# A change to a kernel

A Trainium2 kernel in Tile. Each change is traced through the code before it is run; then its result is given, and at the end why.

## The inputs

From the reference program:

~~~python
kernel_name = 'mk_conv_preact_d4_conv_nhwc192_a2f46e'
~~~

The reference program's inputs, by name, type and shape:

~~~text
x: float32 [8, 56, 56, 192]
L0_conv_p_w: float32 [576, 192]
L0_conv_p_b: float32 [576]
L0_conv_q_w: float32 [576, 192]
L0_conv_q_b: float32 [576]
L0_conv_v_w: float32 [576, 192]
L0_conv_v_b: float32 [576]
L0_conv_o_w: float32 [192, 576]
L0_conv_o_b: float32 [192]
L0_conv_slope: float32 [1, 576]
L0_conv_t1_w0: float32 [32, 1]
L0_conv_t1_b0: float32 [32]
L0_conv_t1_ws: float32 [3, 32, 32]
L0_conv_t1_bs: float32 [3, 32]
L0_conv_t1_wo: float32 [576, 32]
L0_conv_t1_bo: float32 [576]
L0_conv_t2_w0: float32 [32, 1]
L0_conv_t2_b0: float32 [32]
L0_conv_t2_ws: float32 [3, 32, 32]
L0_conv_t2_bs: float32 [3, 32]
L0_conv_t2_wo: float32 [576, 32]
L0_conv_t2_bo: float32 [576]
L1_conv_Wv: float32 [192, 192]
L1_conv_Wa: float32 [192, 486]
L1_conv_ba: float32 [486]
L1_conv_Wp: float32 [192, 192]
L1_conv_bp: float32 [192]
L2_conv_W_uv: float32 [192, 896]
L2_conv_b_uv: float32 [896]
L2_conv_gq_g: float32 [128]
L2_conv_gq_b: float32 [128]
L2_conv_gk_g: float32 [128]
L2_conv_gk_b: float32 [128]
L2_conv_lq_g: float32 [128]
L2_conv_lq_b: float32 [128]
L2_conv_lk_g: float32 [128]
L2_conv_lk_b: float32 [128]
L2_conv_rel_bias: float32 [225]
L2_conv_W_proj: float32 [384, 192]
L2_conv_b_proj: float32 [192]
L3_conv_A: float32 [192, 192]
L3_conv_Bv: float32 [192]
L3_conv_Cv: float32 [192]
L3_conv_Dv: float32 [192]
L3_conv_res_scale: float32 [1]
~~~

## The kernel

This version passes the check below. Parts that the changes do not touch are left out, as marked.

~~~python
from contextlib import ExitStack
import numpy as np
import concourse.bass as bass
import concourse.tile as tile
from concourse import mybir
F32 = mybir.dt.float32
AF = mybir.ActivationFunctionType
ALU = mybir.AluOpType
AX = mybir.AxisListType
PSUM = bass.MemoryType.PSUM
DRAM = bass.MemoryType.DRAM
C = 192
CP = 96
H = 56
HW = H * H
EPS = 1e-5
class Ctx:
    def __init__(self, tc):
        self.tc, self.nc, self.n = tc, tc.nc, 0
    def tile(self, pool, shape, tag, bufs=None):
        self.n += 1
        kw = {} if bufs is None else {"bufs": bufs}
        return pool.tile(list(shape), F32, tag=tag, name=f"{tag}_{self.n}", **kw)
def dma_queue(nc, i):
    return (nc.sync, nc.scalar)[i % 2]
class GroupNorm:
    def __init__(self, cx, es, gmat):
        self.cx = cx
        nc = cx.nc
        pool = es.enter_context(cx.tc.tile_pool(name="gn_c", bufs=1))
        self.g = cx.tile(pool, [CP, CP], "gmat")
        nc.sync.dma_start(self.g, gmat)
        self.eps = cx.tile(pool, [CP, 1], "eps")
        nc.vector.memset(self.eps, EPS)
        self.small = es.enter_context(cx.tc.tile_pool(name="gn_s", bufs=2))
    def __call__(self, xt, psum, tag="gn"):
        cx, nc = self.cx, self.cx.nc
        rstd = cx.tile(self.small, [CP, 2], "rstd")
        nbias = cx.tile(self.small, [CP, 2], "nbias")
        st = cx.tile(self.small, [CP, 2, 7, 6], "st")
        mv = cx.tile(self.small, [CP, 2, 2], "mv")
        for k in range(2):
            for j in range(7):
                nc.vector.bn_stats(st[:, k, j, :], xt[:, k, j * 448 : (j + 1) * 448])
            nc.vector.bn_aggr(mv[:, k, :], st[:, k, :, :].rearrange("p a b -> p (a b)"))
        mean = cx.tile(self.small, [CP, 2], "mean")
        nc.vector.tensor_copy(mean, mv[:, :, 0])
        gm = cx.tile(psum, [CP, 2], tag)
        nc.tensor.matmul(gm, self.g, mean, start=True, stop=True)
        gms = cx.tile(self.small, [CP, 2], "gms")
        nc.vector.tensor_copy(gms, gm)
        dev = cx.tile(self.small, [CP, 2], "dev")
        nc.vector.tensor_tensor(dev, mean, gms, ALU.subtract)
        nc.vector.tensor_tensor(dev, dev, dev, ALU.mult)
        nc.vector.tensor_tensor(dev, dev, mv[:, :, 1], ALU.add)
        gv = cx.tile(psum, [CP, 2], tag)
        nc.tensor.matmul(gv, self.g, dev, start=True, stop=True)
        sd = cx.tile(self.small, [CP, 2], "sd")
        nc.scalar.activation(sd, gv, AF.Sqrt, bias=self.eps)
        nc.vector.reciprocal(rstd, sd)
        nc.vector.scalar_tensor_tensor(nbias, gms, -1.0, rstd, ALU.mult, ALU.mult)
# ... lines 62 to 261 stand in the diff
    v[111] = 0.0
# ... lines 263 to 280 stand in the diff
            f"{t}_w0": i[f"{p}{t}_w0"].reshape(32, 1),
            f"{t}_b0": i[f"{p}{t}_b0"].reshape(32, 1),
# ... lines 283 to 289 stand in the diff
    return bass.AP(ap.tensor, ap.offset, [list(ap.ap[0]), *(list(d) for d in dims)])
def layer1(cx, xin, xout, w, consts):
    tc, nc = cx.tc, cx.nc
    B = len(xin)
    HD, KK, HEADS = 32, 9, 6
    N = 28
    NX = 14
    NG = 8
    NT, NR = 7, 4
    TW = NR * N
    NP = NX * KK
    W1 = H + 1
    HK = HEADS * KK
    scale = 0.25 * HD ** (-0.5)
    with ExitStack() as es:
        gn = GroupNorm(cx, es, consts["gmat"])
        cp = es.enter_context(tc.tile_pool(name="l1c", bufs=1))
        dp = es.enter_context(tc.tile_pool(name="l1d", bufs=3, space=DRAM))
        wv = cx.tile(cp, [CP, 2, C], "wv")
        nc.sync.dma_start(wv, w["Wv"].rearrange("(k p) c -> p k c", p=CP))
        wa = cx.tile(cp, [CP + 1, 2, KK * HK], "wa")
        nc.scalar.dma_start(wa[0:CP], w["Wa"].rearrange("(k p) c -> p k c", p=CP))
        nc.scalar.dma_start(wa[CP : CP + 1, 0], w["ba"])
        wp = cx.tile(cp, [CP, 2, C], "wp")
        nc.sync.dma_start(wp, w["Wp"].rearrange("(k p) c -> p k c", p=CP))
        bp = cx.tile(cp, [CP, 2], "bp")
        nc.scalar.dma_start(bp, w["bp"])
        xcs = [cx.tile(cp, [CP, 2, 2 * NR, N, KK], f"xc{i}") for i in range(2)]
        for xc in xcs:
            nc.vector.memset(xc[:, :, :, 0, :], 0.0)
        pools = [cx.tile(cp, [CP + 1, 2, 2 * NR, N], f"pool{i}") for i in range(2)]
        for pool4 in pools:
            nc.vector.memset(pool4[CP : CP + 1, 0], 4.0)
        bds = [cx.tile(cp, [NP, NG, NX, HK], f"bd{i}") for i in range(2)]
        for bd in bds:
            nc.gpsimd.memset(bd, 0.0)
        xp = es.enter_context(tc.tile_pool(name="l1x", bufs=2))
        wk = es.enter_context(tc.tile_pool(name="l1w", bufs=2))
        ps = es.enter_context(tc.tile_pool(name="l1p", bufs=2, space=PSUM))
        def load(b):
            xt = cx.tile(xp, [CP, 2, HW], "xt")
            for k in range(2):
                nc.sync.dma_start(xt[:, k], xin[b][:, k])
            return xt
        def patches(c):
            b, t0, nt, _ = chunks[c]
            xc, pool4 = xcs[c % 2], pools[c % 2]
            xt, (rstd, nbias) = xts[b], norms[b]
            y0, ny = NR * t0, NR * nt
            if t0 == 0:
                nc.gpsimd.memset(xc[:, :, 0, :, 0:3], 0.0)
            for k in range(2):
                s, o = rstd[:, k : k + 1], nbias[:, k : k + 1]
                v = xt[:, k].rearrange("p (y x) -> p y x", x=H)
                for q in range(KK):
                    i, j = divmod(q, 3)
# ... lines 346 to 348 left out
                    src = v[:, row : row + 2 * (ny - ry) - 1 : 2, x0 : x0 + 2 * (N - rx) - 1 : 2]
                    dst = xc[:, k, ry:ny, rx:, q]
                    if k == 0:
                        nc.scalar.activation(dst, src, AF.Identity, bias=o, scale=s)
                    else:
                        affine(nc.vector, dst, src, s, o)
                acc = pool4[0:CP, k, 0:ny]
                p = [xc[:, k, 0:ny, :, q] for q in (4, 5, 7, 8)]
                nc.gpsimd.tensor_tensor(acc, p[0], p[1], ALU.add)
                nc.gpsimd.tensor_tensor(acc, acc, p[2], ALU.add)
                nc.gpsimd.tensor_tensor(acc, acc, p[3], ALU.add)
        def attention(n):
            c, r0 = place[n]
            pool4 = pools[c % 2]
            pa = cx.tile(ps, [TW, HK, KK], "b")
            for k in range(2):
                nk = CP + 1 - k
                nc.tensor.matmul(
                    pa,
                    pool4[0:nk, k, r0 : r0 + NR, :],
                    wa[0:nk, k, :],
# ... lines 370 to 372 left out
            shape = [TW, HK, KK]
            top = cx.tile(wk, [TW, HK], "top")
            nc.vector.tensor_reduce(top, pa, AX.X, ALU.max)
            at = cx.tile(wk, shape, "at")
            nc.vector.tensor_tensor(at, pa, top.unsqueeze(2).to_broadcast(shape), ALU.subtract)
            nc.scalar.activation(at, at, AF.Exp, scale=scale)
            den = cx.tile(wk, [TW, HK], "den")
            nc.vector.tensor_reduce(den, at, AX.X, ALU.add)
            nc.vector.reciprocal(den, den)
            aq = cx.tile(wk, [TW, KK, HK], "aq")
            nc.vector.tensor_tensor(
                aq.rearrange("n q f -> n f q"), at, den.unsqueeze(2).to_broadcast(shape), ALU.mult
            )
            ad = cx.tile(dp, [TW, KK, HK], "ad")
            nc.sync.dma_start(ad, aq)
            return ad
        def spread(n, ad):
            bd = bds[n % 2]
            av = ad.rearrange("(g x) q f -> x q g f", x=NX)
            for x in range(NX):
                nc.sync.dma_start(bd[x * KK : (x + 1) * KK, :, x, :], av[x])
        def values(n):
            c, r0 = place[n]
            xc = xcs[c % 2]
            v = cx.tile(wk, [NP, NG, C], "v")
            for r in range(NR):
                pv = cx.tile(ps, [NP, 2, C], "v")
                for u in range(2):
                    for k in range(2):
                        nc.tensor.matmul(
                            pv[:, u, :],
                            xc[:, k, r0 + r, u * NX : (u + 1) * NX, :],
# ... lines 405 to 408 left out
                nc.scalar.copy(v[:, 2 * r : 2 * r + 2, :], pv)
            return v
        def attend(n, v, before):
            bd = bds[n % 2]
            now = [cx.tile(ps, [CP, 8, W1], f"y{c}") for c in range(2)]
            for g in range(NG):
                r, half = divmod(g, 2)
                x0 = N * half
                parts = []
                if r:
                    parts.append((now, 2 * r - 1, 0, 3))
                else:
                    parts.append((now, 0, 1, 2))
                    if before is not None:
                        parts.append((before, 7, 0, 1))
                for banks, row, i0, ni in parts:
                    for c in range(2):
                        for j0, nj in ((0, 2), (2, 1)):
                            for u in range(3):
                                h = 3 * c + u
                                rows = slice(u * HD, (u + 1) * HD)
                                nc.tensor.matmul(
                                    sub(banks[c][rows, row, x0 + j0 :], (2, NX), (W1, ni), (1, nj)),
                                    v[:, g, h * HD : (h + 1) * HD],
                                    sub(bd[:, g, 0, h * KK + 3 * i0 + j0 :], (HK, NX), (3, ni), (1, nj)),
                                    start=(g == 0 and banks is now and j0 == 0),
                                    stop=True,
                                    skip_group_check=True,
                                )
            return now
        def fold(xt, t, banks):
            ys = cx.tile(wk, [CP, 2, 8, H], "ys")
            for c in range(2):
                nc.scalar.copy(ys[:, c], banks[c][:, :, 1:])
            for m in range(2):
                pf = cx.tile(ps, [CP, 8 * H], "b")
                for k in range(2):
                    nc.tensor.matmul(
                        pf, wp[:, k, m * CP : (m + 1) * CP], ys[:, k], start=(k == 0), stop=(k == 1)
                    )
                xv = xt[:, m, t * 8 * H : (t + 1) * 8 * H]
                nc.vector.scalar_tensor_tensor(xv, pf, bp[:, m : m + 1], xv, ALU.add, ALU.add)
        def store(b, xt):
# ... lines 452 to 467 left out
        banks = None
        for n, (b, t) in enumerate(strips):
# ... lines 470 to 483 left out
            banks = now
# ... lines 485 to 497 left out
def layer2(cx, xin, xout, w, consts):
    tc, nc = cx.tc, cx.nc
    B = len(xin)
    E, S, WT = 384, 128, 64
    NCH = (HW + 127) // 128
    UNITS = [(4 * u, min(4, NCH - 4 * u)) for u in range((NCH + 3) // 4)]
    with ExitStack() as es:
        gn = GroupNorm(cx, es, consts["gmat"])
        cp = es.enter_context(tc.tile_pool(name="l2c", bufs=1))
        dp = es.enter_context(tc.tile_pool(name="l2d", bufs=1, space=DRAM))
# ... lines 508 to 510 left out
        def load(pool, b):
            xt = cx.tile(pool, [CP, 2, HW], "xt")
            for k in range(2):
                nc.sync.dma_start(xt[:, k], xin[b][:, k])
            return xt
        def normalize(b, xt, xw):
            for k in range(2):
                s, o = norms[:, b, 0, k : k + 1], norms[:, b, 1, k : k + 1]
                for r in range(7):
                    src = xt[:, k, r * 448 : (r + 1) * 448].rearrange("p (i v j) -> p v i j", i=8, j=8)
                    dst = xw[0:CP, k, r * 448 : (r + 1) * 448].rearrange("p (v i j) -> p v i j", i=8, j=8)
                    if r % 2:
                        nc.scalar.activation(dst, src, AF.Identity, bias=o, scale=s)
                    else:
                        affine(nc.vector, dst, src, s, o)
        with ExitStack() as ps1:
            c1 = ps1.enter_context(tc.tile_pool(name="l2c1", bufs=1))
            xp = ps1.enter_context(tc.tile_pool(name="l2x1", bufs=2))
            wk = ps1.enter_context(tc.tile_pool(name="l2w1", bufs=3))
            psa = ps1.enter_context(tc.tile_pool(name="l2a1", bufs=3, space=PSUM))
            psk = ps1.enter_context(tc.tile_pool(name="l2k1", bufs=1, space=PSUM))
# ... lines 532 to 602 left out
        c2 = es.enter_context(tc.tile_pool(name="l2c2", bufs=1))
        psb = es.enter_context(tc.tile_pool(name="l2b", bufs=8, space=PSUM))
# ... lines 605 to 614 left out
        bias = cx.tile(c2, [128, WT], "bias")
# ... lines 616 to 624 left out
        tables = []
        with tc.tile_pool(name="l2t", bufs=1) as tp:
# ... lines 627 to 643 left out
        xp = es.enter_context(tc.tile_pool(name="l2x", bufs=2))
        wp = es.enter_context(tc.tile_pool(name="l2xw", bufs=1))
        wk = es.enter_context(tc.tile_pool(name="l2w", bufs=2))
        n_unit = 0
        xt = load(xp, 0)
# ... lines 649 to 777 left out
def layer3(cx, xin, xout, w, consts):
    tc, nc = cx.tc, cx.nc
    B = len(xin)
    G = 2 if B % 2 == 0 else 1
    NS = G * H + G
    with ExitStack() as es:
        gn = GroupNorm(cx, es, consts["gmat"])
        cp = es.enter_context(tc.tile_pool(name="l3c", bufs=1))
# ... lines 786 to 793 left out
        bv, cv = vec[:, 0, :], vec[:, 1, :]
        xp = es.enter_context(tc.tile_pool(name="l3x", bufs=2))
        hp = es.enter_context(tc.tile_pool(name="l3h", bufs=1))
        wk = es.enter_context(tc.tile_pool(name="l3w", bufs=2))
        psc = es.enter_context(tc.tile_pool(name="l3p", bufs=3, space=PSUM))
        psg = es.enter_context(tc.tile_pool(name="l3g", bufs=2, space=PSUM))
        def load(g):
            xt = cx.tile(xp, [CP, 2, G, HW], "xt")
            for i in range(G):
                for k in range(2):
                    nc.sync.dma_start(xt[:, k, i], xin[g * G + i][:, k])
            return xt
# ... lines 806 to 829 left out
        def step(h, t):
            ps = cx.tile(psc, [CP, 2, NS], "h")
            for m in range(2):
                for k in range(2):
                    nc.tensor.matmul(
                        ps[:, m, :],
                        am[:, k, m * CP : (m + 1) * CP],
                        h[:, k, t - 1, :],
                        start=(k == 0),
                        stop=(k == 1),
                    )
            nc.vector.tensor_tensor(h[:, :, t, :], ps, h[:, :, t, :], ALU.add)
# ... lines 842 to 857 left out
        xt = load(0)
        for g in range(B // G):
            nxt = load(g + 1) if g + 1 < B // G else None
            hh = cx.tile(hp, [CP, 2, H, NS], "hh")
# ... lines 862 to 877 left out
    cx = Ctx(tc)
    B = d["x"].shape[0]
    with ExitStack() as es:
        dp = es.enter_context(tc.tile_pool(name="mid", bufs=1, space=DRAM))
# ... lines 882 to 884 left out
        ims.append([out[b] for b in range(B)])
# ... lines 886 to 892 left out
    B = x.shape[0]
# ... lines 894 to 915 left out
~~~

## The check

Each version is built for the chip and then run in the instruction-level simulator with its race detector on. The run must end, and the outputs must be finite and agree with the reference within bounds. A version can fail by a data race, a semaphore race, a deadlock, NaN or inf, wrong values, a read of memory that it has not written, or a refusal by the build. The simulator fills memory that was never written with NaN and refuses most reads of bytes that still belong to an earlier tile. Tile gives a tile its slot at its first write; tiles of one tag take their slots in the order in which the code first writes them, while other ready work may be reordered; a deadlock over slots is found when the kernel is built.

## Change 1, to the kernel above

~~~diff
--- before.py
+++ after.py
@@ -62,200 +62,474 @@
         return rstd, nbias
 def affine(eng, out, in_, scale, bias):
     eng.tensor_scalar(out, in_, scale, bias, ALU.mult, ALU.add)
+CA, CB = 128, 64
+HH, HQ = H // 2, HW // 2
+def image_dma(queue, dram, xa, xb, store=False):
+    parts = [(xa[0:CP], dram[:, 0]), (xa[CP:CA], dram[0 : CA - CP, 1])]
+    for h in range(2):
+        parts.append((xb[h * CB : (h + 1) * CB], dram[CA - CP :, 1, h * HQ : (h + 1) * HQ]))
+    for s, d in parts:
+        if store:
+            queue.dma_start(d, s)
+        else:
+            queue.dma_start(s, d)
+def sub(ap, *dims):
+    return bass.AP(ap.tensor, ap.offset, [list(ap.ap[0]), *(list(d) for d in dims)])
+class GroupNormSplit:
+    def __init__(self, cx, es, gmat):
+        self.cx = cx
+        nc = cx.nc
+        pool = es.enter_context(cx.tc.tile_pool(name="gs_c", bufs=1))
+        self.g = cx.tile(pool, [128, 2, 2, 128], "gmat")
+        nc.sync.dma_start(self.g, gmat)
+        self.eps = cx.tile(pool, [128, 1], "eps")
+        nc.vector.memset(self.eps, EPS)
+        self.small = es.enter_context(cx.tc.tile_pool(name="gs_s", bufs=2))
+    def spread(self, psum, tag, v):
+        nc = self.cx.nc
+        ps = self.cx.tile(psum, [128, 2], tag)
+        for m in range(2):
+            for k in range(2):
+                nc.tensor.matmul(
+                    ps[:, m : m + 1], self.g[:, k, m, :], v[:, k : k + 1], start=(k == 0), stop=(k == 1)
+                )
+        return ps
+    def __call__(self, xa, xb, psum, tag):
+        cx, nc = self.cx, self.cx.nc
+        mv = cx.tile(self.small, [128, 2, 2], "mv")
+        for k, (x, n) in enumerate(((xa, 7), (xb, 4))):
+            st = cx.tile(self.small, [128, n, 6], f"st{k}")
+            w = x.shape[-1] // n
+            for j in range(n):
+                nc.vector.bn_stats(st[:, j, :], x[:, j * w : (j + 1) * w])
+            nc.vector.bn_aggr(mv[:, k, :], st.rearrange("p a b -> p (a b)"))
+        mean = cx.tile(self.small, [128, 2], "mean")
+        nc.vector.tensor_copy(mean, mv[:, :, 0])
+        gms = cx.tile(self.small, [128, 2], "gms")
+        nc.vector.tensor_copy(gms, self.spread(psum, tag, mean))
+        dev = cx.tile(self.small, [128, 2], "dev")
+        nc.vector.tensor_tensor(dev, mean, gms, ALU.subtract)
+        nc.vector.tensor_tensor(dev, dev, dev, ALU.mult)
+        nc.vector.tensor_tensor(dev, dev, mv[:, :, 1], ALU.add)
+        sd = cx.tile(self.small, [128, 2], "sd")
+        nc.scalar.activation(sd, self.spread(psum, tag, dev), AF.Sqrt, bias=self.eps)
+        rstd = cx.tile(self.small, [128, 2], "rstd")
+        nc.vector.reciprocal(rstd, sd)
+        nbias = cx.tile(self.small, [128, 2], "nbias")
+        nc.vector.scalar_tensor_tensor(nbias, gms, -1.0, rstd, ALU.mult, ALU.mult)
+        return rstd, nbias
 def layer0(cx, xin, xout, w, consts):
     tc, nc = cx.tc, cx.nc
     B = len(xin)
-    D1, NDC = 576, 6
+    NS, DS = 9, 64
+    NC = 5
     NP = 112
+    T2, T1 = slice(0, H), slice(64, 64 + H)
     with ExitStack() as es:
-        gn = GroupNorm(cx, es, consts["gmat"])
+        gn = GroupNormSplit(cx, es, w["gmat"])
         cp = es.enter_context(tc.tile_pool(name="l0c", bufs=1))
         dp = es.enter_context(tc.tile_pool(name="l0d", bufs=1, space=DRAM))
-        ident = cx.tile(cp, [H, H], "ident")
-        nc.sync.dma_start(ident, consts["ident"][0:H, 0:H])
-        toep = []
+        np_ = es.enter_context(tc.tile_pool(name="l0n", bufs=2))
+        tp = es.enter_context(tc.tile_pool(name="l0t", bufs=2))
+        wk = es.enter_context(tc.tile_pool(name="l0w", bufs=2))
+        ps1 = es.enter_context(tc.tile_pool(name="l0a", bufs=4, space=PSUM))
+        ps2 = es.enter_context(tc.tile_pool(name="l0b", bufs=2, space=PSUM))
+        def load_raw(b):
+            xa, xb = cx.tile(np_, [CA, HW], "xa"), cx.tile(np_, [128, HQ], "xb")
+            image_dma(nc.sync, xin[b], xa, xb)
+            return xa, xb
+        first = load_raw(0)
+        ident = cx.tile(cp, [128, 128], "ident")
+        nc.sync.dma_start(ident, consts["ident"])
+        wqv = [cx.tile(cp, [128, 9, 128], f"wqv{k}") for k in range(2)]
+        wp = [cx.tile(cp, [128, NC, 128], f"wp{k}") for k in range(2)]
+        for k in range(2):
+            nc.scalar.dma_start(wqv[k], w[f"w_qv{k}"])
+        bqv = cx.tile(cp, [128, 9], "bqv")
+        nc.scalar.dma_start(bqv, w["b_qv"])
+        eds = []
         with ExitStack() as pes:
             pp = pes.enter_context(tc.tile_pool(name="l0p", bufs=1))
-            pps = pes.enter_context(tc.tile_pool(name="l0pp", bufs=2, space=PSUM))
             rpe = cx.tile(pp, [32, NP], "rpe")
             nc.sync.dma_start(rpe, consts["rpe"])
-            sl = cx.tile(pp, [CP, NDC], "sl")
+            sl = cx.tile(pp, [DS, NS], "sl")
             nc.sync.dma_start(sl, w["slope"])
             nc.vector.tensor_scalar(sl, sl, 0.0, 1.0, ALU.max, ALU.min)
             nc.vector.tensor_scalar(sl, sl, 1.0 - 0.95, 0.95, ALU.mult, ALU.add)
-            decay = cx.tile(pp, [CP, NDC, NP], "decay")
+            decay = cx.tile(pp, [DS, NP, NS], "decay")
             nc.vector.memset(decay, 1.0)
-            nc.vector.tensor_copy(decay[:, :, 56], sl)
-            nc.vector.tensor_copy(decay[:, :, 54], sl)
+            nc.vector.tensor_copy(decay[:, 56, :], sl)
+            nc.vector.tensor_copy(decay[:, 54, :], sl)
             n = 1
             while n < 55:
                 m = min(n, 55 - n)
-                for dc in range(NDC):
-                    by = decay[:, dc, 55 + n : 56 + n]
-                    nc.vector.tensor_scalar(
-                        decay[:, dc, 56 + n : 56 + n + m], decay[:, dc, 56 : 56 + m], by, None, ALU.mult
-                    )
-                    nc.vector.tensor_scalar(
-                        decay[:, dc, 55 - n - m : 55 - n], decay[:, dc, 55 - m : 55], by, None, ALU.mult
-                    )
+                by = decay[:, 55 + n : 56 + n, :].to_broadcast([DS, m, NS])
+                nc.vector.tensor_tensor(
+                    decay[:, 56 + n : 56 + n + m, :], decay[:, 56 : 56 + m, :], by, ALU.mult
+                )
+                nc.vector.tensor_tensor(
+                    decay[:, 55 - n - m : 55 - n, :], decay[:, 55 - m : 55, :], by, ALU.mult
+                )
                 n += m
             for t in (1, 2):
-                w0 = cx.tile(pp, [32, 1], f"w0{t}")
-                b0 = cx.tile(pp, [32, 1], f"b0{t}")
-                ws = cx.tile(pp, [32, 3, 32], f"ws{t}")
-                bs = cx.tile(pp, [32, 3], f"bs{t}")
-                wo = cx.tile(pp, [32, D1], f"wo{t}")
-                bo = cx.tile(pp, [CP, NDC], f"bo{t}")
+                w0 = cx.tile(pp, [32, 1], "mw0")
+                b0 = cx.tile(pp, [32, 1], "mb0")
+                ws = cx.tile(pp, [32, 3, 32], "mws")
+                bs = cx.tile(pp, [32, 3], "mbs")
+                wo = cx.tile(pp, [32, NS * DS], "mwo")
+                bo = cx.tile(pp, [DS, NS], "mbo")
                 for i, (dst, name) in enumerate(
                     ((w0, "w0"), (b0, "b0"), (ws, "ws"), (bs, "bs"), (wo, "wo"), (bo, "bo"))
                 ):
                     dma_queue(nc, i).dma_start(dst, w[f"t{t}_{name}"])
-                hh = cx.tile(pp, [32, NP], f"h{t}", bufs=2)
+                hh = cx.tile(pp, [32, NP], "mh", bufs=2)
                 affine(nc.vector, hh, rpe, w0, b0)
                 nc.vector.tensor_scalar(hh, hh, 0.0, None, ALU.max)
                 for i in range(3):
-                    ps = cx.tile(pps, [32, NP], "mlp")
+                    ps = cx.tile(ps1, [32, NP], "b")
                     nc.tensor.matmul(ps, ws[:, i, :], hh, start=True, stop=True)
-                    hh = cx.tile(pp, [32, NP], f"h{t}", bufs=2)
+                    hh = cx.tile(pp, [32, NP], "mh", bufs=2)
                     nc.vector.tensor_scalar(hh, ps, bs[:, i : i + 1], 0.0, ALU.add, ALU.max)
-                e = cx.tile(pp, [CP, NDC, NP], f"e{t}")
-                for dc in range(NDC):
-                    ps = cx.tile(pps, [CP, NP], "mlpo")
-                    nc.tensor.matmul(ps, wo[:, dc * CP : (dc + 1) * CP], hh, start=True, stop=True)
+                e = cx.tile(pp, [DS, NS, NP], f"e{t}")
+                for s in range(NS):
+                    ps = cx.tile(ps1, [DS, NP], "b")
+                    nc.tensor.matmul(ps, wo[:, s * DS : (s + 1) * DS], hh, start=True, stop=True)
                     nc.vector.scalar_tensor_tensor(
-                        e[:, dc, :], ps, bo[:, dc : dc + 1], decay[:, dc, :], ALU.add, ALU.mult
+                        e[:, s, :], ps, bo[:, s : s + 1], decay[:, :, s], ALU.add, ALU.mult
                     )
-                ed = cx.tile(dp, [CP, NDC, NP], f"ed{t}")
-                nc.sync.dma_start(ed, e)
-                tx = cx.tile(dp, [H, NDC, CP, H], f"tx{t}")
-                for j in range(H):
-                    dma_queue(nc, j).dma_start(
-                        tx[j], ed[:, :, 55 - j : 111 - j].rearrange("p k i -> k p i")
+                ed = cx.tile(dp, [NS * DS + 1, NP], f"ed{t}")
+                nc.sync.dma_start(ed[0 : NS * DS].rearrange("(s d) o -> d s o", d=DS), e)
+                nc.sync.dma_start(ed[NS * DS :], e[0:1, 0, :])
+                eds.append(ed)
+        xp = es.enter_context(tc.tile_pool(name="l0x", bufs=1))
+        tables = [cx.tile(dp, [2, H, DS, H], f"tt{s}") for s in range(NS)]
+        for k in range(2):
+            nc.scalar.dma_start(wp[k], w[f"w_p{k}"])
+        bp = cx.tile(cp, [128, NC], "bp")
+        nc.scalar.dma_start(bp, w["b_p"])
+        wo = cx.tile(cp, [128, NC, C], "wo")
+        nc.scalar.dma_start(wo, w["w_o"])
+        bo = cx.tile(cp, [128, 2], "bo")
+        nc.scalar.dma_start(bo, w["b_o"])
+        qv = cx.tile(cp, [128, H, 120], "qv")
+        nc.vector.memset(qv[:, :, H:64], 0.0)
+        qq = cx.tile(cp, [120, DS, H], "qq")
+        for _ in range(4):
+            z = cx.tile(ps1, [128, 512], "b")
+            nc.vector.memset(z, 0.0)
+        def normalize(xa, xb):
+            rstd, nbias = gn(xa, xb, ps1, "b")
+            for k, x in enumerate((xa, xb)):
+                affine(nc.vector, x, x, rstd[:, k : k + 1], nbias[:, k : k + 1])
+        def toeplitz(b, s):
+            tt = cx.tile(tp, [120, DS, H], "tt")
+            if b:
+                for r, rows in enumerate((T2, T1)):
+                    nc.sync.dma_start(tt[rows], tables[s][r])
+                return tt
+            n = DS // 4
+            for u in range(4):
+                st = cx.tile(wk, [120, n, NP], "st", bufs=1)
+                for r, rows in enumerate((T2, T1)):
+                    ed = eds[1 - r]
+                    at = ed.offset + (s * DS + u * n) * NP
+                    src = bass.AP(ed.tensor, at, [[1, H], [1, n * NP]])
+                    nc.sync.dma_start(st[rows].rearrange("p d o -> p (d o)"), src)
+                    nc.gpsimd.tensor_copy(tt[rows, u * n : (u + 1) * n, :], st[rows, :, 0:H])
+            for r, rows in enumerate((T2, T1)):
+                nc.sync.dma_start(tables[s][r], tt[rows])
+            return tt
+        def project(xn, c, g):
+            n = 7 * H
+            sqv = []
+            tail = c == NC - 1
+            def gates(m):
+                j = 2 * c + m
+                ps = cx.tile(ps2, [128, 2, 512], "c")
+                for h in range(2):
+                    at = h * HQ + g * n
+                    nc.tensor.matmul(
+                        ps[:, h, 0:n], wqv[0][:, j, :], xn[0][:, at : at + n], start=True, stop=False
                     )
-                toep.append(tx)
-        wqv = cx.tile(cp, [CP + 1, 2, NDC, C], "wqv")
-        nc.sync.dma_start(wqv[0:CP], w["w_qv"].rearrange("(k p) c d -> p k c d", p=CP))
-        nc.scalar.dma_start(wqv[CP : CP + 1, 0], w["b_qv"])
-        wp = cx.tile(cp, [CP, 2, D1], "wp")
-        nc.sync.dma_start(wp, w["w_p"].rearrange("(k p) d -> p k d", p=CP))
-        bp = cx.tile(cp, [CP, NDC], "bp")
-        nc.scalar.dma_start(bp, w["b_p"])
-        wo = cx.tile(cp, [CP, NDC, C], "wo")
-        nc.scalar.dma_start(wo, w["w_o"].rearrange("(k p) c -> p k c", p=CP))
-        bo = cx.tile(cp, [CP, 2], "bo")
-        nc.scalar.dma_start(bo, w["b_o"])
-        xs = cx.tile(cp, [CP + 1, 2, H, 120], "xs")
-        nc.vector.memset(xs[:, :, :, H:64], 0.0)
-        nc.vector.memset(xs[CP : CP + 1, 0, :, 0:H], 1.0)
-        nc.vector.memset(xs[CP : CP + 1, 0, :, 64:120], 1.0)
-        lt = cx.tile(cp, [120, CP, H], "lt")
-        rt = cx.tile(cp, [120, CP, H], "rt")
-        nc.gpsimd.memset(lt[32:64], 0.0)
-        nc.gpsimd.memset(rt[32:64], 0.0)
-        ot = cx.tile(cp, [H, H, CP], "ot")
-        xp = es.enter_context(tc.tile_pool(name="l0x", bufs=2))
-        wk = es.enter_context(tc.tile_pool(name="l0w", bufs=2))
-        psa = es.enter_context(tc.tile_pool(name="l0a", bufs=2, space=PSUM))
-        psb = es.enter_context(tc.tile_pool(name="l0b", bufs=4, space=PSUM))
-        def load(b):
-            xt = cx.tile(xp, [CP, 2, HW], "xt")
+                for h in range(2):
+                    rows = slice(h * CB, (h + 1) * CB)
+                    nc.tensor.matmul(
+                        ps[:, h, 0:n], wqv[1][rows, j, :], xn[1][rows, g * n : (g + 1) * n],
+                        start=False, stop=True,
+                    )
+                if tail:
+                    for i, name in enumerate("qv"):
+                        t = cx.tile(wk, [128, 2, n], f"s{name}")
+                        rows = slice(i * DS, (i + 1) * DS)
+                        nc.scalar.activation(
+                            t[0:DS], ps[rows, :, 0:n], AF.Silu, bias=bqv[rows, j : j + 1]
+                        )
+                        sqv.append(t[0:DS])
+                else:
+                    t = cx.tile(wk, [128, 2, n], "sq" if m == 0 else "sv")
+                    nc.scalar.activation(t, ps[:, :, 0:n], AF.Silu, bias=bqv[:, j : j + 1])
+                    sqv.append(t)
+                if len(sqv) == 2:
+                    multiply()
+            def multiply():
+                rows = slice(0, DS if tail else 128)
+                nc.vector.tensor_tensor(
+                    sub(qv[rows, 7 * g :, 64 + H - 1 :], (HH * 120, 2), (120, 7), (-1, H)),
+                    *(t.rearrange("p u (h w) -> p u h w", w=H) for t in sqv), ALU.mult,
+                )
+                for u in range(2):
+                    eng = nc.vector if g == 3 and u else nc.gpsimd
+                    eng.tensor_tensor(
+                        sub(qv[rows, :, H - 1 - 7 * g - HH * u :], (120, H), (-1, 7)),
+                        *(t[:, u].rearrange("p (h w) -> p w h", w=H) for t in sqv), ALU.mult,
+                    )
+            return [lambda m=m: gates(m) for m in range(1 if tail else 2)]
+        def turn(s, k, ps=None):
+            e = s % 2 * DS
+            ps = cx.tile(ps1, [120, DS, 8], "b") if ps is None else ps
+            for i in range(8):
+                nc.tensor.transpose(
+                    ps[:, :, i], qv[e : e + DS, 8 * k + i, :], ident[e : e + DS, e : e + DS]
+                )
+            return lambda: keep(k, ps)
+        def keep(k, ps):
+            dst = qq[:, :, 8 * k : 8 * k + 8]
+            if k % 2:
+                nc.scalar.copy(dst, ps)
+            else:
+                nc.vector.tensor_copy(dst, ps)
+        def ahead(s):
+            ps = cx.tile(ps2, [128, 2, 512], "c")
             for k in range(2):
-                nc.sync.dma_start(xt[:, k], xin[b][:, k])
-            return xt
-        def normalize(xt):
-            rstd, nbias = gn(xt, psb, "b")
-            for k in range(2):
-                v = xt[:, k].rearrange("p (h w) -> p h w", w=H)
-                s, o = rstd[:, k : k + 1], nbias[:, k : k + 1]
-                affine(nc.vector, xs[0:CP, k, :, 64:120], v, s, o)
-                nc.scalar.activation(
-                    xs[0:CP, k, :, 0:H].rearrange("p w h -> p h w"), v, AF.Identity, bias=o, scale=s
+                kept.append(turn(s, k, ps[0:120, k].rearrange("p (d i) -> p d i", i=8)))
+        def convolve(s, tt, ot, between):
+            tail = s == NS - 1
+            for r in range(2 if tail else 1):
+                banks = [cx.tile(ps1, [128, 8, H], "b") for _ in range(4)]
+                def product(rows, k, v, u, first):
+                    d = (r * 32 if tail else u * 32) + 8 * k + v
+                    a, b = (qq, tt) if rows is T2 else (tt, qq)
+                    nc.tensor.matmul(
+                        banks[k][u * 64 : u * 64 + H, v, :], a[rows, d, :], b[rows, d, :],
+                        start=(first and v == 0), stop=True, skip_group_check=True,
+                    )
+                for i, (k2, k1) in enumerate(((0, 2), (1, 3), (2, 0), (3, 1))):
+                    if i == 2:
+                        for f in between[r]:
+                            f()
+                    for v in range(8):
+                        for u in range(1 if tail else 2):
+                            product(T2, k2, v, u, i < 2)
+                            product(T1, k1, v, u, i < 2)
+                for k in (2, 0, 3, 1):
+                    if tail:
+                        dst = ot[0:H, :, r * 32 + 8 * k : r * 32 + 8 * k + 8]
+                        src = banks[k][0:H].rearrange("p d h -> p h d")
+                    else:
+                        d0 = s % 4 * 32 + 8 * k
+                        dst, src = ot[:, d0 : d0 + 8, :], banks[k][0:120]
+                    if k % 2:
+                        nc.scalar.copy(dst, src)
+                    else:
+                        nc.vector.tensor_copy(dst, src)
+        def add(m, j, x, ps):
+            if j == 0:
+                nc.vector.scalar_tensor_tensor(x, ps, bo[:, m : m + 1], x, ALU.add, ALU.add)
+            else:
+                nc.vector.tensor_tensor(x, ps, x, ALU.add)
+        def post(j, xn, ot, acc):
+            n = 4 * H
+            def gate(g):
+                pss = [cx.tile(ps2, [128, 2, 512], "c") for _ in range(2)]
+                for u in range(2):
+                    for h in range(2):
+                        at = h * HQ + g * n
+                        nc.tensor.matmul(
+                            pss[u][:, h, 0:n], wp[0][:, 2 * j + u, :], xn[0][:, at : at + n],
+                            start=True, stop=False,
+                        )
+                for u in range(2):
+                    for h in range(2):
+                        rows = slice(h * CB, (h + 1) * CB)
+                        nc.tensor.matmul(
+                            pss[u][:, h, 0:n], wp[1][rows, 2 * j + u, :],
+                            xn[1][rows, g * n : (g + 1) * n], start=False, stop=True,
+                        )
+                sps = []
+                for u in range(2):
+                    sp = cx.tile(wk, [128, 2, n], f"sp{u}")
+                    nc.scalar.activation(
+                        sp, pss[u][:, :, 0:n], AF.Silu, bias=bp[:, 2 * j + u : 2 * j + u + 1]
+                    )
+                    sps.append(sp)
+                pt = cx.tile(ps2, [128, 2, 512], "c")
+                for h in range(2):
+                    for i in range(4):
+                        nc.tensor.transpose(
+                            pt[:, h, i * 120 : (i + 1) * 120],
+                            ot[:, :, h * HH + 4 * g + i],
+                            ident[0:120, 0:120],
+                        )
+                pos = []
+                for u in range(2):
+                    po = cx.tile(wk, [128, 2, 4, H], f"po{u}")
+                    src = pt[:, :, 0:480].rearrange("p h (i c) -> p h i c", c=120)
+                    nc.vector.tensor_tensor(
+                        po, sps[u].rearrange("p h (i c) -> p h i c", c=H),
+                        src[:, :, :, u * 64 : u * 64 + H], ALU.mult,
+                    )
+                    pos.append(po.rearrange("p h i c -> p h (i c)"))
+                return pos
+            def out(g, pos):
+                if g == 6:
+                    both = cx.tile(ps2, [128, 2, 512], "c")
+                    pa, pb = both[:, 0, 0 : 2 * n].rearrange("p (h i) -> p h i", h=2), both[:, 1, 0:n]
+                else:
+                    pa, pb = cx.tile(ps1, [128, 2, n], "b"), cx.tile(ps1, [128, n], "b")
+                for u in range(2):
+                    nc.tensor.matmul(
+                        pa, wo[:, 2 * j + u, 0:CA], pos[u], start=(u == 0), stop=(u == 1)
+                    )
+                for u in range(2):
+                    for h in range(2):
+                        nc.tensor.matmul(
+                            pb[h * CB : (h + 1) * CB], wo[:, 2 * j + u, CA:], pos[u][:, h, :],
+                            start=(u == 0), stop=(u == 1), skip_group_check=True,
+                        )
+                xv = acc[0].rearrange("p (h c) -> p h c", h=2)[:, :, g * n : (g + 1) * n]
+                add(0, j, xv, pa)
+                add(1, j, acc[1][:, g * n : (g + 1) * n], pb)
+            state = {}
+            def step(g):
+                if g < 7:
+                    state[g] = gate(g)
+                if g and g != 6:
+                    out(g - 1, state.pop(g - 1))
+            steps = [lambda g=g: step(g) for g in range(8)]
+            steps.insert(6, lambda: out(5, state.pop(5)))
+            return steps
+        def post_tail(xn, ot, acc):
+            n = 7 * H
+            sides = [slice(p * DS, (p + 1) * DS) for p in range(2)]
+            def rows(x, r0, p):
+                return x.rearrange("p (i two w) -> p i two w", two=2, w=H)[:, r0 : r0 + 7, p, :]
+            def step(g):
+                ps = cx.tile(ps2, [128, 2, 512], "c")
+                for h in range(2):
+                    for p in range(2):
+                        nc.tensor.matmul(
+                            ps[sides[p], h, 0:n], wp[0][:, NC - 1, 0:DS],
+                            rows(xn[0], h * 14 + g * 7, p),
+                            start=True, stop=False, skip_group_check=True,
+                        )
+                for p in range(2):
+                    for h in range(2):
+                        nc.tensor.matmul(
+                            ps[sides[p], h, 0:n], wp[1][sides[h], NC - 1, 0:DS],
+                            rows(xn[1][sides[h]], g * 7, p),
+                            start=False, stop=True, skip_group_check=True,
+                        )
+                sp = cx.tile(wk, [128, 2, n], "sq")
+                nc.scalar.activation(sp, ps[:, :, 0:n], AF.Silu, bias=bp[:, NC - 1 : NC])
+                pt = cx.tile(ps2, [128, 2, 512], "c")
+                for h in range(2):
+                    for i in range(7):
+                        r = h * HH + g * 14 + 2 * i
+                        nc.tensor.transpose(
+                            pt[:, h, i * H : (i + 1) * H],
+                            ot[0:H, r : r + 2, :].rearrange("p i d -> p (i d)"),
+                            ident[0:H, 0:H],
+                        )
+                po = cx.tile(wk, [128, 2, n], "sv")
+                nc.vector.tensor_tensor(po, sp, pt[:, :, 0:n], ALU.mult)
+                for h in range(2):
+                    pas = [cx.tile(ps1, [128, n], "b") for _ in range(2)]
+                    for p in range(2):
+                        nc.tensor.matmul(
+                            pas[p], wo[sides[p], NC - 1, 0:CA], po[sides[p], h, :], start=True, stop=True
+                        )
+                    for p in range(2):
+                        add(0, NC - 1, rows(acc[0], h * 14 + g * 7, p), pas[p].rearrange("p (i w) -> p i w", w=H))
+                pbs = [cx.tile(ps1, [128, n], "b") for _ in range(2)]
+                for h in range(2):
+                    for p in range(2):
+                        nc.tensor.matmul(
+                            pbs[p][sides[h]], wo[sides[p], NC - 1, CA:], po[sides[p], h, :],
+                            start=True, stop=True, skip_group_check=True,
+                        )
+                for p in range(2):
+                    add(1, NC - 1, rows(acc[1], g * 7, p), pbs[p].rearrange("p (i w) -> p i w", w=H))
+            return [lambda g=g: step(g) for g in range(2)]
+        def merge(a, b):
+            n = max(len(a), len(b))
+            for i in range(n):
+                for x in (a, b):
+                    for f in x[i * len(x) // n : (i + 1) * len(x) // n]:
+                        f()
+        def new_acc(b):
+            acc = cx.tile(xp, [CA, HW], "acca"), cx.tile(xp, [128, HQ], "accb")
+            image_dma(nc.sync, xin[b], *acc)
+            return acc
+        es.enter_context(tc.manual_schedule(engines={mybir.EngineType.PE}))
+        xn = first
+        normalize(*xn)
+        tt = toeplitz(0, 0)
+        for g in range(4):
+            merge(project(xn, 0, g), [])
+        fill, after, nxt, kept = [], None, None, []
+        for b in range(B):
+            acc = None
+            for s in range(NS):
+                even, end = s % 2 == 0, s == NS - 1
+                last = b == B - 1
+                for f in kept:
+                    f()
+                hold = 2 if end and last else 0
+                merge(
+                    [lambda k=k: turn(s, k)() for k in range(len(kept), 7)], fill[: len(fill) - hold]
                 )
-        def load_toeplitz(dc):
-            nc.sync.dma_start(lt[0:H], toep[1][:, dc])
-            nc.sync.dma_start(rt[64:120], toep[0][:, dc])
-        def qv(dc, g):
-            ps = cx.tile(psa, [120, 2, 512], "qv")
-            for u in range(4):
-                i = 4 * g + u
-                for k in range(2):
-                    nk = CP + 1 - k
-                    nc.tensor.matmul(
-                        ps[:, u // 2, (u % 2) * C : (u % 2 + 1) * C],
-                        xs[0:nk, k, i, :],
-                        wqv[0:nk, k, dc, :],
-                        start=(k == 0),
-                        stop=(k == 1),
-                    )
-            sq = cx.tile(wk, [120, 2, 2, 2, CP], "sq")
-            nc.scalar.activation(
-                sq.rearrange("p a b c d -> p a (b c d)"), ps[:, :, 0 : 2 * C], AF.Silu
-            )
-            sv = sq.rearrange("p a b c d -> p (a b) c d")
-            for eng, dst, r in ((nc.vector, rt, 0), (nc.gpsimd, lt, 64)):
-                eng.tensor_tensor(
-                    dst[r : r + H, :, 4 * g : 4 * g + 4].rearrange("p d i -> p i d"),
-                    sv[r : r + H, :, 0, :],
-                    sv[r : r + H, :, 1, :],
-                    ALU.mult,
-                )
-        def convolve():
-            for g in range(12):
-                ps = cx.tile(psb, [H, 8, H], "b")
-                for u in range(8):
-                    d = 8 * g + u
-                    nc.tensor.matmul(ps[:, u, :], lt[:, d, :], rt[:, d, :], start=True, stop=True)
-                dst = ot[:, :, 8 * g : 8 * g + 8].rearrange("p w d -> p d w")
-                if g % 3 == 2:
-                    nc.scalar.copy(dst, ps)
+                fill, kept = fill[len(fill) - hold :], []
+                if after is not None:
+                    image_dma(nc.sync, xout[b - 1], *after, store=True)
+                    after = None
+                if s == 0:
+                    acc = new_acc(b)
+                    if not last:
+                        nxt = load_raw(b + 1)
+                if s == 5 and not last:
+                    normalize(*nxt)
+                if not (end and last):
+                    t_next = toeplitz(b + end, (s + 1) % NS)
+                if s % 4 == 0:
+                    ot = cx.tile(cp, [H, H, DS] if end else [120, 128, H], "ot")
+                if end and last:
+                    between = [fill[0:1], fill[1:2]]
+                elif even and not end:
+                    between = [[lambda: ahead(s + 1)]]
                 else:
-                    nc.vector.tensor_copy(dst, ps)
-        def post(xt, dc, g):
-            pt = cx.tile(psb, [CP, 8, H], "b")
-            for u in range(8):
-                nc.tensor.transpose(pt[:, u, :], ot[:, 8 * g + u, :], ident)
-            pp = cx.tile(psb, [CP, 8, H], "b")
-            for k in range(2):
-                nc.tensor.matmul(
-                    pp,
-                    wp[:, k, dc * CP : (dc + 1) * CP],
-                    xs[0:CP, k, 8 * g : 8 * g + 8, 0:H],
-                    start=(k == 0),
-                    stop=(k == 1),
-                )
-            sp = cx.tile(wk, [CP, 8, H], "sp")
-            nc.scalar.activation(sp, pp, AF.Silu, bias=bp[:, dc : dc + 1])
-            po = cx.tile(wk, [CP, 8, H], "po")
-            nc.vector.tensor_tensor(po, sp, pt, ALU.mult)
-            for m in range(2):
-                py = cx.tile(psb, [CP, 8, H], "b")
-                nc.tensor.matmul(py, wo[:, dc, m * CP : (m + 1) * CP], po, start=True, stop=True)
-                xv = xt[:, m].rearrange("p (h w) -> p w h", w=H)[:, 8 * g : 8 * g + 8, :]
-                if dc == 0:
-                    nc.vector.scalar_tensor_tensor(xv, py, bo[:, m : m + 1], xv, ALU.add, ALU.add)
-                else:
-                    nc.vector.tensor_tensor(xv, py, xv, ALU.add)
-        xt = load(0)
-        for b in range(B):
-            normalize(xt)
-            nxt = load(b + 1) if b + 1 < B else None
-            for dc in range(NDC):
-                load_toeplitz(dc)
-                for g in range(14):
-                    qv(dc, g)
-                    if dc and g % 2:
-                        post(xt, dc - 1, g // 2)
-                convolve()
-            for g in range(7):
-                post(xt, NDC - 1, g)
-            for k in range(2):
-                nc.scalar.dma_start(xout[b][:, k], xt[:, k])
-            xt = nxt
+                    c = 0 if end else s // 2 + 1
+                    steps = [f for g in range(4) for f in project(nxt if end else xn, c, g)]
+                    n = 2 if end else 1
+                    merge(steps[:-n], [])
+                    between = [[f] for f in steps[-n:]]
+                convolve(s, tt, ot, between)
+                fill = post(s // 4, xn, ot, acc) if s in (3, 7) else []
+                tt = t_next
+            fill, after = post_tail(xn, ot, acc), acc
+            xn = nxt
+        merge(fill, [])
+        image_dma(nc.sync, xout[B - 1], *after, store=True)
 def gn_matrix():
     g = np.zeros((CP, CP), np.float32)
     for i in range(0, CP, 6):
         g[i : i + 6, i : i + 6] = 1.0 / 6.0
     return g
+def gn_matrix_split():
+    group = np.arange(C) // 6
+    of = np.stack([group[:CA], np.tile(group[CA:], 2)])
+    g = (of[:, :, None, None] == of[None, None]).astype(np.float32)
+    g *= np.array([1 / 6, 1 / 12], np.float32)[:, None, None, None]
+    return g.transpose(1, 0, 2, 3)
 def rpe_row():
     k = np.arange(112)
     v = np.where(k < 55, -(k + 1.0), k - 55.0)
@@ -263,18 +537,37 @@
     return np.broadcast_to(v.astype(np.float32), (32, 112)).copy()
 def lay_l0(i):
     p = "L0_conv_"
+    q, v = i[p + "q_w"].T, i[p + "v_w"].T
+    cols = []
+    for c in range(4):
+        cols += [(q, range(128 * c, 128 * c + 128)), (v, range(128 * c, 128 * c + 128))]
+    qv = np.stack(
+        [a[:, list(r)] for a, r in cols] + [np.concatenate([q[:, 512:], v[:, 512:]], axis=1)], axis=1
+    )
+    bq, bv = i[p + "q_b"], i[p + "v_b"]
+    bqv = np.stack(
+        [(bq if n % 2 == 0 else bv)[list(r)] for n, (_, r) in enumerate(cols)]
+        + [np.concatenate([bq[512:], bv[512:]])],
+        axis=1,
+    )
+    sub, d = np.divmod(np.arange(128), 32)
+    order = [256 * j + 64 * sub + 32 * u + d for j in range(2) for u in range(2)]
+    order.append(512 + np.arange(128) % 64)
+    pw, ow = i[p + "p_w"].T, i[p + "o_w"].T
+    wp = np.stack([pw[:, o] for o in order], axis=1)
+    twice = lambda a: np.concatenate([a[CA:], a[CA:]])
+    bo = i[p + "o_b"]
     out = {
-        "w_qv": np.concatenate(
-            [i[p + "q_w"].T.reshape(C, 6, CP), i[p + "v_w"].T.reshape(C, 6, CP)], axis=2
-        ),
-        "b_qv": np.concatenate(
-            [i[p + "q_b"].reshape(1, 6, CP), i[p + "v_b"].reshape(1, 6, CP)], axis=2
-        ),
-        "w_p": i[p + "p_w"].T,
-        "b_p": i[p + "p_b"].reshape(6, CP).T,
-        "w_o": i[p + "o_w"].T,
-        "b_o": i[p + "o_b"].reshape(2, CP).T,
-        "slope": i[p + "slope"].reshape(6, CP).T,
+        "w_qv0": qv[:CA],
+        "w_qv1": twice(qv),
+        "b_qv": bqv,
+        "w_p0": wp[:CA],
+        "w_p1": twice(wp),
+        "b_p": np.stack([i[p + "p_b"][o] for o in order], axis=1),
+        "w_o": np.stack([ow[o] for o in order], axis=1),
+        "b_o": np.stack([bo[:CA], np.tile(bo[CA:], 2)], axis=1),
+        "slope": i[p + "slope"].reshape(9, 64).T,
+        "gmat": gn_matrix_split(),
     }
     for t in ("t1", "t2"):
         out |= {
@@ -283,7 +576,7 @@
             f"{t}_ws": i[f"{p}{t}_ws"].transpose(2, 0, 1),
             f"{t}_bs": i[f"{p}{t}_bs"].T,
             f"{t}_wo": i[f"{p}{t}_wo"].T,
-            f"{t}_bo": i[f"{p}{t}_bo"].reshape(6, CP).T,
+            f"{t}_bo": i[f"{p}{t}_bo"].reshape(9, 64).T,
         }
     return {n: np.ascontiguousarray(a) for n, a in out.items()}
 def sub(ap, *dims):
~~~

### Trace

1. The hunks in order.
   - First hunk: adds `image_dma`, `sub` and `GroupNormSplit`, and rewrites `layer0` with 128-row image tiles (`xa`, `xb`).
   - Its SBUF pools are `gs_c`, `gs_s`, `l0c`, `l0n`, `l0t`, `l0w`, `l0p`, `l0x`. PSUM tags are "b" (4 slots, one bank) and "c" (2 slots, two banks). DRAM tiles are `ed1`, `ed2`, `tt0..8`. PE order becomes manual.
   - `gn_matrix_split` is new.
   - Second and third hunks: `lay_l0` gets new names, orders and shapes, and `bo` becomes 9 by 64.

2. PSUM space. "b" holds at most [120,64,8] = 2048 B, so 4 banks. "c" is [128,2,512], so 2 x 2 banks. All 8 banks are used and none is over.

3. SBUF in bytes, padded to 32.
   - gs_c 2080, gs_s 2 x 512 = 1024.
   - l0c: 512 + 9216 + 5120 + 64 + 32 + 3840 + 32 + 26880 (`qv`) + 14336 (`qq`) + 28672 (`ot`) = 88704.
   - l0n 2 x 18816 = 37632, l0t 2 x 14336 = 28672.
   - l0w: `st` 7168, `sq` and `sv` 12544, `sp0/1` 7168, `po0/1` 7168 = 34048.
   - l0x 18816. The sum is 210976, against about 208 KiB, so about 1,850 B remain. `l0p` (about 16352 B) closes before `l0x` opens and is smaller. It fits, narrowly.

4. GroupNorm. Does the split average correctly? `of[:, :, None, None] == of[None, None]` gives (2,128,2,128), weighted 1/6 and 1/12 by source k, then transposed to (128,2,2,128), the shape of `self.g`. Each half of `xb` counts 1/12, twice per channel. Widths 448 and 392 divide 3136 and 1568. In `spread`, m=1's start clears bits only after m=0 has finished. Sound.

5. Toeplitz source. `bass.AP(ed.tensor, at, [[1, H], [1, n * NP]])` gives st[row,d,o] = e[d, o+row] for o+row <= 110. The last read runs 55 elements into row 576, which `ed[NS * DS :]` fills. The old table was e[55-j+i], so row = 55-j, and `qv` must be reversed. First multiply: column 119-w at row 28u+7g+h. Second: column 55-7g-28u-i at row w; for g=3, u=1 it ends at column 0. Both match. Columns 56:64 are zeroed by the memset. The negative steps keep every address inside `qv`.

6. Channel order. `product` uses d = 32u+8k+v at partitions 64u, and `ot` gets index (s%4)*32+8k+v. The channel is 256j+64sub+32u+d, which is the host's `order`. The tail uses r*32+8k+v, host 512 + arange%64. `post_tail` row pairs h*14+g*7 and h*28+g*14+2i agree.

7. Accumulation bits in `convolve`. Bank 0: T2 at i=0 has start at v=0 for u=0 (quadrants 0,1) and u=1 (quadrants 2,3); v=1..7 find clear bits and overwrite. At i=2, T1 adds without start. Banks 2, 0 and 3, 1 follow likewise. This is the rule of the Trainium skill's PSUM page, which clears bank x written quadrants.

8. Row tiles meeting in one bank? T2 (rows 0) and T1 (rows 64) alternate on banks (0,2), (1,3), (2,0), (3,1). The joins are bank 2 then 1, 3 then 2, and 0 then 3. Gates put h=0 and h=1 in different banks, and `pas[p]` and `pbs[p]` separate p. No two adjacent row tiles share a bank.

9. Slots under fixed PE order. `convolve` holds all four "b" tiles, so does anything in `between` ask for "b"? `ahead`, `gates` and `gate(6)` take "c", and `out` at `if g == 6` takes "c" too. `gate(6)` needs a third "c", freed by the Silu of `pss[0]`. `ahead` leaves one "c" until `kept` runs at the next s, before other fill. No cycle.

10. Lifetimes with one buffer.
    - `ot` new at s=4: `post(0)` fill has run before the copies. On the last image at s=8, the held `step(6)` reads old `ot` at i==2 of r=0, ahead of the new writes.
    - `acca`: the store of `after` precedes `new_acc`.
    - `load_raw(b+1)` comes after `post_tail` of b-1.
    - `tt`: two slots, s and s+1.
    - `lambda: ahead(s + 1)` runs within its own iteration.
    All close.

11. Tail activation. `t[0:DS]` is written from `ps[64:128]` with bias `bqv[64:128]`. Input and bias share partitions and the output shifts to 0, a legal start. `multiply` then reads both inputs from partition 0, so no quadrant difference arises.

12. Which bytes does the drain of `convolve` read? For s=0: `dst, src = ot[:, d0 : d0 + 8, :], banks[k][0:120]`. The matmuls write `banks[k][u * 64 : u * 64 + H, v, :]`, that is partitions 0..55 and 64..119. Partitions 56..63 of this tile have no writer: M=56 changes only bits on the inactive partitions, and the skill says their data stays untouched.

13. What closes that? Only `z = cx.tile(ps1, [128, 512], "b")` with its memset, four times. Those are other tiles of the tag, and the GroupNorm tiles and seven `turn` tiles take the slots afterwards. `turn` writes all 120 rows, so the bytes are finite and NaN is unlikely. They still hold an earlier tile's data, however, and nothing in the present tile covers rows 56..63 before the 0:120 copy. The tail avoids it with `banks[k][0:56]`; the other eight s do not.

14. Does the value matter? Rows 56..63 of `ot` become columns 56..63 of `pt`, and `src[:, :, :, u * 64 : u * 64 + H]` skips them. The numbers would be right; only the read itself is at issue. By the check's statement, most reads of bytes that still belong to an earlier tile are refused.

15. The rest. The size of `consts["ident"]` lies in omitted lines, and `w["gmat"]` comes from `lay_l0`. Table loads for b>0 follow the stores on the same DRAM tiles.

16. Weighing. Arithmetic, slots, banks and space close. One access does not: the copy of `banks[k][0:120]` over partitions 56..63, met in the first `convolve` on every schedule. If ownership passes with the slot rather than with each written byte, the version should pass. The stated rule points to a refused read, so the forecast is a stale-tile read, held with moderate confidence.

Verdict before the run: it reads memory that it has not written, or goes out of bounds (chance of passing: 46 in 100).

### Result

The version failed with a data race.

~~~text
PsumBankConflict: PSUM bank conflict (core 0): PE WRITE(b_155_543) and the earlier PE WRITE(b_155_543) both use PSUM bank 0, partitions 0-31, and nothing orders them: the earlier instruction is PE instruction #150 and engine PE is only synchronized with PE instructions through #120. PSUM collision: two Tensor Engine matmuls from different row tiles (stationary operands at SBUF partitions 64 and 0, tiling mode 64x64) write the same PSUM bank quadrant (partitions 0-55 and 0-55) without ordering. The PE array runs different row tiles of one tiling mode concurrently; on trn2 this is NRT error 1004 (PSUM_COLLISION) at 4 or more fp32 columns per matmul and silently wrong sums at 1-2 columns.
Prior Instruction I-574 :  PE Matmult out=[dt.float32@b_155_543_set+392:[[448, 56], [1, 56]]] in=[dt.float32@qq_99_291_set+230664:[[3584, 56], [1, 56]], dt.float32@tt_115_344_set+230664:[[3584, 56], [1, 56]]] start_tensor_calc=False stop_tensor_calc=True tile_size=(64, 64) tile_position=(64, 0) 
Current Instruction I-626 :  PE Matmult out=[dt.float32@b_155_543_set:[[448, 56], [1, 56]]] in=[dt.float32@tt_115_344_set+896:[[3584, 56], [1, 56]], dt.float32@qq_99_291_set+896:[[3584, 56], [1, 56]]] start_tensor_calc=False stop_tensor_calc=True tile_size=(64, 64) tile_position=(0, 0) 
~~~

## Trying a fix

The message names two PE writes to one "b" tile in bank 0, partitions 0-31. Offset 392 is v=7, and the prior `qq` address is partition 64, d=23: T1, k=2, u=0, at i=0. The current `tt` address is partition 0, d=16: T2, k=2, v=0, with start false, at i=2. PE instruction #150 is unordered because PE is synchronized only through #120. Step 8 looked only at adjacent row tiles. `for i, (k2, k1) in enumerate(((0, 2), (1, 3), (2, 0), (3, 1))):` returns to every bank with the other row tile, and queue order does not order those writes. Banks 0, 1 and 3 have the same slip. A repair can make PE wait for the earlier round. Vector reads of banks 2 and 3, covering both column halves, supply this, because their next T2 writes must wait for the reads.

~~~diff
--- before.py
+++ after.py
@@ -316,4 +316,8 @@
                 for i, (k2, k1) in enumerate(((0, 2), (1, 3), (2, 0), (3, 1))):
                     if i == 2:
+                        live = H if tail else 120
+                        for k in (2, 3):
+                            mark = cx.tile(wk, [live, 8], "mark")
+                            nc.vector.tensor_copy(mark, banks[k][0:live, :, 0])
                         for f in between[r]:
                             f()
~~~

The read of bank 2 waits for the last T1 write of i=0, and with it every earlier PE write, so banks 2 and 0 may change row tile. The read of bank 3 does the same for banks 3 and 1 after i=1. The two `mark` slots add 64 B to 210976 B, within about 208 KiB. The risks are partitions 56 to 63, which the final copy reads as well, and a second fault hidden so far. Chance of passing: 68 in 100.

The patched version read memory that it had not written, or went out of bounds.

~~~text
RuntimeError: Attempt to read data for psum tensor b_155_543 (id: 48) accessed memory that's potentially conflicting with
  - b_140_475 (line 23, 
~~~

### A second try, on top of the first

The run no longer shows the PsumBankConflict. What shows now is the fault left by the first patch, which read partitions 56 to 63. The message, cut after `b_140_475 (line 23,`, says that a read of `b_155_543` touched memory that may belong to `b_140_475`. The first message shows `b_155_543` as bank k=2 of `convolve`. Its matmuls write `u * 64 : u * 64 + H`, partitions 0-55 and 64-119, while both the `mark` copy and the final copy read 0:120. Steps 12 and 13 found this for the final copy, from change 1's `dst, src = ot[:, d0 : d0 + 8, :], banks[k][0:120]`. In this try both copies read only the written halves. The transposes in `gate` read all 120 rows of `ot`, so this try also gives rows 56-63 a writer: a memset of `ot[32:64]` before the copies.

~~~diff
--- before.py
+++ after.py
@@ -316,8 +316,9 @@
                 for i, (k2, k1) in enumerate(((0, 2), (1, 3), (2, 0), (3, 1))):
                     if i == 2:
-                        live = H if tail else 120
                         for k in (2, 3):
-                            mark = cx.tile(wk, [live, 8], "mark")
-                            nc.vector.tensor_copy(mark, banks[k][0:live, :, 0])
+                            mark = cx.tile(wk, [120, 8], "mark")
+                            for u in range(1 if tail else 2):
+                                part = slice(u * 64, u * 64 + H)
+                                nc.vector.tensor_copy(mark[part], banks[k][part, :, 0])
                         for f in between[r]:
                             f()
@@ -327,14 +328,16 @@
                             product(T1, k1, v, u, i < 2)
                 for k in (2, 0, 3, 1):
-                    if tail:
-                        dst = ot[0:H, :, r * 32 + 8 * k : r * 32 + 8 * k + 8]
-                        src = banks[k][0:H].rearrange("p d h -> p h d")
-                    else:
-                        d0 = s % 4 * 32 + 8 * k
-                        dst, src = ot[:, d0 : d0 + 8, :], banks[k][0:120]
-                    if k % 2:
-                        nc.scalar.copy(dst, src)
-                    else:
-                        nc.vector.tensor_copy(dst, src)
+                    for u in range(1 if tail else 2):
+                        part = slice(u * 64, u * 64 + H)
+                        if tail:
+                            dst = ot[part, :, r * 32 + 8 * k : r * 32 + 8 * k + 8]
+                            src = banks[k][part].rearrange("p d h -> p h d")
+                        else:
+                            d0 = s % 4 * 32 + 8 * k
+                            dst, src = ot[part, d0 : d0 + 8, :], banks[k][part]
+                        if k % 2:
+                            nc.scalar.copy(dst, src)
+                        else:
+                            nc.vector.tensor_copy(dst, src)
         def add(m, j, x, ps):
             if j == 0:
@@ -507,4 +510,6 @@
                 if s % 4 == 0:
                     ot = cx.tile(cp, [H, H, DS] if end else [120, 128, H], "ot")
+                    if not end:
+                        nc.gpsimd.memset(ot[32:64], 0.0)
                 if end and last:
                     between = [fill[0:1], fill[1:2]]
~~~

Every PSUM read in `convolve` now names only partitions its matmuls wrote, and the split `mark` reads still cover both halves, so the ordering stays. The memset moves the first write of `ot` earlier, but at s=0 and s=4 the readers of the old `ot` have been issued in the preceding `merge`. The tail keeps its held steps, since `end` skips the memset. Space is unchanged. A fault in parts not yet reached remains the risk. Chance of passing: 74 in 100.

The patched version passed the check.

The run confirms the two patches together; the hunks were not tested singly, and the version was not run on a chip. The Vector reads give PE a real wait, so the race is cured. Given up are PE's freedom to start the second half without waiting for Vector, and single copies: each non-tail `convolve` now empties four banks with eight copies. The four `z` memsets stay, although they give rows 56 to 63 no writer in the present tile.

## Why change 1 failed

The deciding rule is in the message and on the Trainium skill's PSUM page: different row tiles of one tiling mode may not write one bank quadrant at the same time, and software must order them. Before the change, `convolve` formed each product with one matmul over all 120 rows of `lt` and `rt`, so a bank never met a second row tile.

The second fault has the check's own rule, that most reads of bytes that still belong to an earlier tile are refused. The second run shows that rows which the new tile never writes can still belong to the earlier one. The old `ps` of [H, 8, H] had no gap between column halves.

On a chip the harm of the race is unclear. The PSUM page measures error 1004 or wrong sums for overlapping row tiles. The TensorE page, however, says matmuls start and end in program order, and about 50 instructions make overlap of this pair unlikely. Not run.

The trace in hindsight. Step 8 went wrong. It named the right hazard but closed it with "No two adjacent row tiles share a bank", as if only neighbouring matmuls needed ordering. Its own list of pairs shows each bank written by one row tile in the first half and by the other in the second. In the first `convolve`, which the message reports, no printed line between them makes PE wait for the first-half matmuls: `ahead` only issues transposes to a "c" tile. Step 16 inherits the error when it counts the banks among the things that close.

Steps 12 to 14 held, and the second run bore out the refused read that they expected. Step 16 called that copy the one access that does not close. It comes after the second-half matmuls of the same `convolve`, so the race was met first. The first try read the same rows earlier, although its forecast named them as a risk. The patched version reads only the written halves and fills `ot[32:64]` beforehand. The space sum of step 3 recounts correctly.

To carry over. When matmuls of one tiling mode whose stationary operands lie in different row tiles, here at SBUF partitions 0 and 64, write the same PSUM bank and quadrant, look for a wait between the last write of one row tile and the first of the other. The check does not take distance in the PE queue as that wait. Check also that each read of the bank names only partitions that the present tile has written.
